# Masked six-head attention with output projection, residual and layer normalisation

A Trainium2 kernel in raw Bass, and a series of changes to it. Each change is traced through the code, then its result is given.

The kernel handles 128 batches in 32 groups of four; every engine runs a prologue, a loop that takes two groups per trip, and a written-out ending. The tensor engine computes Q, K and V from high and low float32r parts, then scores, context and output projection in PSUM. The vector engine does masking, row maxima, 32×32 block turns and statistics, the scalar engine exponentials and PSUM copies, and gpsimd mask biases, probability scaling and normalisation. Probabilities are transposed by a block turn, a store to `p_out` and four block loads into `pT`, except for the last two batches, which the tensor engine transposes. Counting semaphores order all buffers, and `past(eng, sem, n)` waits for n + 1 increments or emits nothing when that value is not positive.

## The inputs

The reference program's inputs, by name, type and shape:

~~~text
x: float32 [128, 128, 384]
adj: bool [128, 128, 128]
L0_gnn_Wq: float32 [384, 384]
L0_gnn_bq: float32 [384]
L0_gnn_Wk: float32 [384, 384]
L0_gnn_bk: float32 [384]
L0_gnn_Wv: float32 [384, 384]
L0_gnn_bv: float32 [384]
L0_gnn_Wf: float32 [384, 384]
L0_gnn_bf: float32 [384]
~~~

## The kernel

This version passes the check below.

~~~python
from contextlib import ExitStack
import concourse.bass as bass
from concourse import mybir
ALU = mybir.AluOpType
ACT = mybir.ActivationFunctionType
AX = mybir.AxisListType
F32 = mybir.dt.float32
F32R = mybir.dt.float32r
U8 = mybir.dt.uint8
P = 128
BATCH = 128
SEQ = 128
HID = 384
HEADS = 6
HEAD = HID // HEADS
KC = HID // P
MATS = HEADS // 2
GROUP = 4
GTOK = GROUP * SEQ
GROUPS = BATCH // GROUP
LAST = GROUPS - 1
TURN = 2
BANK = 512
BLK = 32
BLOCKS = SEQ // BLK
MASKED = -9000000000000000.0
LOWEST = -3.0e38
SCALE = 1.0 / HEAD ** 0.5
EPS = 1e-5
RING = TURN * GROUP
BY_MATMUL = GROUP
BY_SCALAR = tuple(range(BATCH - 8, BATCH - 1))
TURNED_HERE = (BATCH - 2, BATCH - 1)
TURNS = GROUPS // TURN - 1
QK_JOBS = [("q", 0), ("k", 0), ("q", 1), ("k", 1), ("k", 2), ("q", 2)]
CTX_BANKS = (0, 3, 1, 4)
NJ = len(QK_JOBS)
HALF = NJ // 2
WARM_UPS = (10, 4)
DMA = 16
def real(g, count=GROUPS):
    return not isinstance(g, int) or 0 <= g < count
def past(eng, sem, n, per=1):
    value = (n + 1) * per
    if isinstance(value, int) and value <= 0:
        return
    eng.wait_ge(sem, value)
def run_steps(eng, step, first=0, turns=TURNS):
    for g in range(first, TURN):
        step(g // TURN, g % TURN)
    with eng.Fori(1, turns) as i:
        for c in range(TURN):
            step(i, c)
    for g in range(turns * TURN, LAST):
        step(g // TURN, g % TURN)
def attention_block(nc, x, adj, wq, bq, wk, bk, wv, bv, wf, bf, out):
    ctx = ExitStack()
    with ctx:
        def sb(name, shape, dt=F32):
            return ctx.enter_context(nc.sbuf_tensor(name, shape, dt))
        def sem(name):
            return ctx.enter_context(nc.semaphore(name))
        x_in = sb("x_in", [P, RING, HID])
        x_bias = sb("x_bias", [P, RING, HID])
        x_blocks = sb("x_blocks", [P, TURN, KC, GROUP * BLOCKS, BLK])
        xT = sb("xT", [P, GROUP, KC, SEQ])
        xT_hi = sb("xT_hi", [P, TURN, KC, GTOK], F32R)
        xT_lo = sb("xT_lo", [P, TURN, KC, GTOK], F32R)
        w_hi = {m: sb(f"w{m}_hi", [P, KC, HID], F32R) for m in "qkvf"}
        w_lo = {m: sb(f"w{m}_lo", [P, KC, HID], F32R) for m in "qkvf"}
        qT = sb("qT", [P, TURN, MATS, GTOK])
        kT = sb("kT", [P, TURN, MATS, GTOK])
        v_sb = sb("v_sb", [P, RING, HID])
        adj_u8 = sb("adj_u8", [P, TURN, GROUP, SEQ], U8)
        mask_bias = sb("mask_bias", [P, GROUP, SEQ])
        probs = sb("probs", [P, GROUP, HEADS, SEQ])
        row_max = sb("row_max", [P, GROUP, HEADS])
        neg_max = sb("neg_max", [P, GROUP, HEADS])
        row_sum = sb("row_sum", [P, GROUP, HEADS])
        inv_sum = sb("inv_sum", [P, GROUP, HEADS])
        p_turned = sb("p_turned", [P, 2, BLOCKS, HEADS, BLK])
        pT = sb("pT", [P, GROUP, BLOCKS, HEADS, BLK])
        p_out = nc.dram_tensor("p_out", (RING, P, HEADS * SEQ), F32).ap()
        cT_hi = sb("cT_hi", [P, GROUP, KC, SEQ], F32R)
        cT_lo = sb("cT_lo", [P, GROUP, KC, SEQ], F32R)
        y_sb = sb("y_sb", [P, GROUP, HID])
        w_raw = {"q": y_sb[:, 0:KC, :]}
        for m, later in (("v", probs[:, 0:2, :, :].rearrange("p e h k -> p (e h k)")),
                         ("k", probs[:, 2:4, :, :].rearrange("p e h k -> p (e h k)")),
                         ("f", pT[:, :, :, :, :].rearrange("p n a h j -> p (n a h j)"))):
            w_raw[m] = later[:, 0:KC * HID].rearrange("p (c n) -> p c n", n=HID)
        stats = sb("stats", [P, GROUP, 6])
        mean_var = sb("mean_var", [P, 3 * GROUP, 2])
        var_eps = sb("var_eps", [P, 3 * GROUP, 1])
        rstd = sb("rstd", [P, 3 * GROUP, 1])
        scaled_mean = sb("scaled_mean", [P, 3 * GROUP, 1])
        minus_half = sb("minus_half", [P, 1])
        ident = sb("ident", [P, P])
        bq_col = sb("bq_col", [P, KC])
        bk_col = sb("bk_col", [P, KC])
        bv_col = sb("bv_col", [P, KC])
        ones = sb("ones", [P, P])
        bv_rows = sb("bv_rows", [P, KC, HID])
        bf_row = sb("bf_row", [P, HID])
        bias_row = sb("bias_row", [P, HID])
        def ps(name, banks):
            return ctx.enter_context(nc.psum_tensor(name, [P, banks * BANK], F32))
        scores_ps = ps("scores_ps", 6)
        work_ps = [ps("work_ps0", 1), ps("work_ps1", 1)]
        def apart(eng):
            eng.nop(nofuse=True)
        def score_cols(e, h):
            tile = e * MATS + h // 2
            first = (h % 2 * MATS + tile // 4) * BANK + tile % 4 * SEQ
            return slice(first, first + SEQ)
        def ctx_bank(e):
            bank = CTX_BANKS[e]
            return scores_ps[:, bank * BANK:(bank + 1) * BANK]
        bias_bank = scores_ps[:, 5 * BANK:5 * BANK + HID]
        def stats_slot(e, n):
            late = n // GROUP - LAST + 2 if isinstance(n, int) else 0
            return max(late, 0) * GROUP + e
        def y_slot(e, n):
            if isinstance(n, int) and n >= LAST * GROUP:
                return qT[:, 0, :, :].rearrange("p m t -> p (m t)")[:, e * HID:(e + 1) * HID]
            if isinstance(n, int) and n >= (LAST - 1) * GROUP:
                return xT[:, e, :, :].rearrange("p k s -> p (k s)")
            return y_sb[:, e, :]
        def turned_bank(e, half):
            return work_ps[half] if e == GROUP - 1 else scores_ps[:, (2 + half * MATS) * BANK:(3 + half * MATS) * BANK]
        def tokens(e):
            return slice(e * SEQ, (e + 1) * SEQ)
        def chunks(ap):
            return ap[:, 0:HID].rearrange("p (c s) -> p c s", c=KC)
        def by_matmul(n):
            return isinstance(n, int) and n < BY_MATMUL
        def xT_bank(e):
            return scores_ps[:, e * BANK:(e + 1) * BANK]
        def xT_source(e, n):
            return chunks(xT_bank(e)) if by_matmul(n) else xT[:, e, :, :]
        x_loaded = [sem(f"x_loaded{n}") for n in range(RING)]
        x_blocks_loaded = [sem(f"x_blocks_loaded{n}") for n in range(TURN)]
        adj_loaded = [sem(f"adj_loaded{n}") for n in range(TURN)]
        y_stored = [sem(f"y_stored{n}") for n in range(GROUP)]
        p_stored = [sem(f"p_stored{n}") for n in range(2)]
        pT_landed = [sem(f"pT_landed{n}") for n in range(GROUP)]
        wf_loaded = sem("wf_loaded")
        w_part_loaded = {m: [sem(f"w{m}_loaded{k}") for k in range(KC)] for m in "qkv"}
        qk_biases_loaded = sem("qk_biases_loaded")
        vf_biases_loaded = sem("vf_biases_loaded")
        half_ready = sem("half_ready")
        ident_ready = sem("ident_ready")
        w_split = {m: sem(f"w{m}_split") for m in "qkvf"}
        w_hi_ready = {m: sem(f"w{m}_hi_ready") for m in "qkvf"}
        ones_ready = sem("ones_ready")
        bv_scaled = sem("bv_scaled")
        bias_mm = sem("bias_mm")
        bias_row_ready = sem("bias_row_ready")
        scores_done = sem("scores_done")
        pT_done = sem("pT_done")
        pT_copied = sem("pT_copied")
        v_done = sem("v_done")
        out_done = sem("out_done")
        qk_done = sem("qk_done")
        ctx_done = sem("ctx_done")
        xT_done = sem("xT_done")
        cT_split = sem("cT_split")
        xT_split = sem("xT_split")
        x_turned = sem("x_turned")
        blocks_turned = sem("blocks_turned")
        max_found = sem("max_found")
        max_negated = sem("max_negated")
        sum_inverted = sem("sum_inverted")
        y_added = sem("y_added")
        y_stats = sem("y_stats")
        y_aggr = sem("y_aggr")
        var_ready = sem("var_ready")
        cT_hi_ready = sem("cT_hi_ready")
        xT_hi_ready = sem("xT_hi_ready")
        exp_done = sem("exp_done")
        v_copied = sem("v_copied")
        qk_copied = sem("qk_copied")
        masked_ready = sem("masked_ready")
        x_biased = sem("x_biased")
        probs_ready = sem("probs_ready")
        rstd_ready = sem("rstd_ready")
        y_ready = sem("y_ready")
        mean_scaled = sem("mean_scaled")
        scalar_y_ready = sem("scalar_y_ready")
        last_y_ready = sem("last_y_ready")
        def first_of(i, c):
            return (TURN * i + c) * GROUP
        def load_weight_rows(eng, m, w, k):
            eng.dma_start(w_raw[m][:, k, :], w[k * P:(k + 1) * P, :]).then_inc(w_part_loaded[m][k], DMA)
        def load_weight_part(eng, m, w, k):
            cols = slice(k * P, (k + 1) * P)
            eng.dma_start(w_raw[m][:, :, cols], w[:, cols].rearrange("(c p) n -> p c n", p=P)
                          ).then_inc(w_part_loaded[m][k], DMA)
        def part(m, k):
            return (slice(k, k + 1), slice(0, HID)) if m == "v" else (slice(0, KC), slice(k * P, (k + 1) * P))
        def load_bias_column(eng, dst, b, loaded):
            eng.dma_start(dst[:, :], b.rearrange("(c p) -> p c", p=P), allow_slow_non_contiguous=True
                          ).then_inc(loaded, DMA)
        block = ctx.enter_context(nc.Block())
        @block.sync
        def _(sp):
            def load_x(n, slot):
                past(sp, x_biased, n - RING)
                if isinstance(n, int):
                    past(sp, xT_done, min(n - RING, BY_MATMUL - 1))
                sp.dma_start(x_in[:, slot, :], x[bass.ds(n, 1), :, :].rearrange("b p d -> p (b d)")
                             ).then_inc(x_loaded[slot], DMA)
            def load_x_blocks(i, c, moves):
                g, slot = TURN * i + c, c % TURN
                if moves[0] == 0:
                    past(sp, x_turned, (g - 2) * GROUP + GROUP - 1 - BY_MATMUL)
                rows = x[bass.ds(g * GROUP, GROUP), :, :].rearrange("n (a j) d -> j (n a) d", j=BLK)
                for m in moves:
                    k, b = m // BLOCKS, m % BLOCKS
                    first = k * P + b * BLK
                    sp.dma_start(x_blocks[b * BLK:(b + 1) * BLK, slot, k, :, :],
                                 rows[:, :, first:first + BLK]).then_inc(x_blocks_loaded[slot], DMA)
            def load_adj(i, c):
                g, slot = TURN * i + c, c % TURN
                past(sp, masked_ready, (g - 2) * GROUP + GROUP - 1)
                sp.dma_start(adj_u8[:, slot, :, :],
                             adj[bass.ds(g * 2 * (GROUP // 2), GROUP), :, :].rearrange("b q k -> q b k")
                             ).then_inc(adj_loaded[slot], DMA)
            def store_blocks(c, e, n):
                past(sp, blocks_turned, n)
                sp.dma_start(p_out[c * GROUP + e], p_turned[:, e % 2, :, :, :].rearrange("p b h j -> p (b h j)")
                             ).then_inc(p_stored[e % 2], DMA)
            def load_blocks(i, c, e, n):
                past(sp, p_stored[e % 2], 2 * (TURN * i + c) + e // 2, per=DMA)
                past(sp, ctx_done, n - GROUP)
                for b in range(BLOCKS):
                    sp.dma_start(pT[b * BLK:(b + 1) * BLK, e, :, :, :].rearrange("i a h j -> i a (h j)"),
                                 p_out[c * GROUP + e].rearrange("(a i) (b f) -> b i a f", a=BLOCKS, b=BLOCKS)[b]
                                 ).then_inc(pT_landed[e], DMA)
            def store_y(e, n):
                if isinstance(n, int) and n in BY_SCALAR:
                    sp.wait_ge(scalar_y_ready, BY_SCALAR.index(n) + 1)
                elif isinstance(n, int) and n == BATCH - 1:
                    sp.wait_ge(last_y_ready, 1)
                else:
                    past(sp, y_ready, n)
                sp.dma_start(out[bass.ds(n, 1), :, :].rearrange("b p d -> p (b d)"), y_slot(e, n)
                             ).then_inc(y_stored[e], DMA)
            def step(i, c):
                g, n = TURN * i + c, first_of(i, c)
                if real(g + 3) and not by_matmul(n + 3 * GROUP):
                    load_x_blocks(i, c + 3, range(0, 4))
                if real(g - 2):
                    for e in (2, 3):
                        store_y(e, n - 2 * GROUP + e)
                if real(g + 2):
                    load_adj(i, c + 2)
                if real(g + 1) and not by_matmul(n + GROUP):
                    for e in range(GROUP):
                        load_x(n + GROUP + e, (c + 1) % TURN * GROUP + e)
                if real(g):
                    store_blocks(c, 0, n)
                if real(g + 3) and not by_matmul(n + 3 * GROUP):
                    load_x_blocks(i, c + 3, range(4, 8))
                if real(g):
                    load_blocks(i, c, 0, n)
                    store_blocks(c, 1, n + 1)
                if real(g + 3) and not by_matmul(n + 3 * GROUP):
                    load_x_blocks(i, c + 3, range(8, 12))
                if real(g):
                    load_blocks(i, c, 1, n + 1)
                    for e in (2, 3):
                        store_blocks(c, e, n + e)
                        load_blocks(i, c, e, n + e)
                if real(g - 1):
                    for e in (0, 1):
                        store_y(e, n - GROUP + e)
            def beginning():
                load_x(0, 0)
                load_weight_rows(sp, "v", wv, 1)
                for n in range(1, GROUP):
                    load_x(n, n)
                load_weight_part(sp, "k", wk, 0)
                load_bias_column(sp, bq_col, bq, qk_biases_loaded)
                load_bias_column(sp, bk_col, bk, qk_biases_loaded)
                load_weight_part(sp, "k", wk, 1)
                load_weight_part(sp, "q", wq, 2)
                load_bias_column(sp, bv_col, bv, vf_biases_loaded)
                sp.dma_start(bf_row[:, :], bf.rearrange("(a n) -> a n", a=1).broadcast_to([P, HID])
                             ).then_inc(vf_biases_loaded, DMA)
                sp.dma_start(w_raw["f"][:, :, :], wf.rearrange("(c p) n -> p c n", p=P)).then_inc(wf_loaded, DMA)
            def ending():
                n = LAST * GROUP
                store_y(2, n - 2 * GROUP + 2)
                for e in (0, 1):
                    store_blocks(LAST % TURN, e, n + e)
                    load_blocks(LAST // TURN, LAST % TURN, e, n + e)
                store_y(3, n - 2 * GROUP + 3)
                for e in range(GROUP):
                    store_y(e, n - GROUP + e)
                for e in range(GROUP):
                    store_y(e, n + e)
            beginning()
            run_steps(sp, step, -2, TURNS - 1)
            ending()
            for slot in range(GROUP):
                sp.wait_ge(y_stored[slot], DMA * GROUPS)
        @block.tensor
        def _(pe):
            def split_product(dst, pairs, done, n_chunks=KC):
                for k in range(n_chunks):
                    s_hi, s_lo, m_hi, m_lo = pairs(k)
                    nc.tensor.matmul(dst, s_hi, m_hi, start=k == 0, stop=False)
                    nc.tensor.matmul(dst, s_hi, m_lo, start=False, stop=False)
                    last = nc.tensor.matmul(dst, s_lo, m_hi, start=False, stop=k == n_chunks - 1)
                last.then_inc(done, 1)
            def scores(i, c):
                g, n = TURN * i + c, first_of(i, c)
                past(pe, qk_copied, g, per=NJ)
                past(pe, y_added, n - GROUP - 1)
                if isinstance(g, int) and g == 0:
                    pe.wait_ge(xT_split, BY_MATMUL)
                for e in range(GROUP):
                    if isinstance(g, int) and g == 0 and e == 2:
                        pe.wait_ge(bias_row_ready, 1)
                    for h in range(HEADS):
                        rows = slice(h % 2 * HEAD, (h % 2 + 1) * HEAD)
                        last = nc.tensor.matmul(scores_ps[:, score_cols(e, h)], qT[rows, c, h // 2, tokens(e)],
                                                kT[rows, c, h // 2, tokens(e)], start=True, stop=True)
                    last.then_inc(scores_done, 1)
            def ctx_product(i, c, e):
                g, n = TURN * i + c, first_of(i, c) + e
                past(pe, v_copied, n)
                if isinstance(n, int) and n in TURNED_HERE:
                    pe.wait_ge(pT_copied, 2 * (TURNED_HERE.index(n) + 1))
                else:
                    past(pe, pT_landed[e], g, per=BLOCKS * DMA)
                if isinstance(g, int) and g == LAST:
                    past(pe, y_added, n - GROUP)
                else:
                    past(pe, max_found, first_of(i, c) + GROUP + max(e, 1) - (e == 3))
                dst = ctx_bank(e)
                for h in range(HEADS):
                    half = h % 2 * HEAD
                    last = nc.tensor.matmul(dst[half:half + HEAD, h // 2 * SEQ:(h // 2 + 1) * SEQ],
                                            v_sb[:, c % TURN * GROUP + e, h * HEAD:(h + 1) * HEAD],
                                            pT[:, e, :, h, :], start=True, stop=True)
                last.then_inc(ctx_done, 1)
            def out_product(e, n):
                if isinstance(n, int) and n == 0:
                    pe.wait_ge(w_split["f"], KC)
                pe.wait_ge(cT_split, n + 1)
                split_product(ctx_bank(e)[:, 0:HID], lambda k: (
                    cT_hi[:, e, k, :], cT_lo[:, e, k, :], w_hi["f"][:, k, :], w_lo["f"][:, k, :]), out_done)
            def qk_product(i, c, j):
                mat, m = QK_JOBS[j]
                g, n = TURN * i + c, first_of(i, c)
                if isinstance(g, int) and g == 0:
                    pe.wait_ge(w_split[mat], m + 1)
                past(pe, xT_split, n + GROUP - 1)
                if j < 2:
                    past(pe, v_copied, max(n - GROUP, 0) + 2 + j if isinstance(n, int) else n - GROUP + 2 + j)
                else:
                    past(pe, qk_copied, g * NJ + j - 2)
                split_product(work_ps[j % 2][:, :], lambda k: (
                    w_hi[mat][:, k, m * P:(m + 1) * P], w_lo[mat][:, k, m * P:(m + 1) * P],
                    xT_hi[:, c % TURN, k, :], xT_lo[:, c % TURN, k, :]), qk_done)
            def v_operands(c, e):
                return lambda k: (xT_hi[:, c % TURN, k, tokens(e)], xT_lo[:, c % TURN, k, tokens(e)],
                                  w_hi["v"][:, k, :], w_lo["v"][:, k, :])
            def v_product(i, c, e):
                g, n = TURN * i + c, first_of(i, c) + e
                past(pe, xT_split, n)
                if e >= 2:
                    past(pe, v_copied, n - 2)
                elif not isinstance(g, int) or g > 0:
                    past(pe, qk_copied, g * NJ + NJ - 2 + e)
                split_product(work_ps[e % 2][:, 0:HID], v_operands(c, e), v_done)
            def first_v():
                pe.wait_ge(xT_split, 1)
                dst = work_ps[0][:, 0:HID]
                for k in range(KC):
                    x_hi, x_lo, v_hi, v_lo = v_operands(0, 0)(k)
                    pe.wait_ge(w_split["v"], k + 1)
                    nc.tensor.matmul(dst, x_hi, v_hi, start=k == 0, stop=False)
                    nc.tensor.matmul(dst, x_hi, v_lo, start=False, stop=False)
                    last = nc.tensor.matmul(dst, x_lo, v_hi, start=False, stop=k == KC - 1)
                last.then_inc(v_done, 1)
            def transpose_x(n):
                pe.wait_ge(x_loaded[n], DMA)
                past(pe, xT_split, n - GROUP)
                for k in range(KC):
                    last = nc.tensor.transpose(xT_bank(n % GROUP)[:, k * SEQ:(k + 1) * SEQ],
                                               x_in[:, n, k * P:(k + 1) * P], ident[:, :])
                last.then_inc(xT_done, 1)
            def transpose_p(e, n):
                pe.wait_ge(probs_ready, n + 1)
                if e == GROUP - 1:
                    pe.wait_ge(v_copied, n + 1)
                for h in range(HEADS):
                    last = nc.tensor.transpose(turned_bank(e, h // MATS)[:, h % MATS * SEQ:(h % MATS + 1) * SEQ],
                                               probs[:, e, h, :], ident[:, :])
                last.then_inc(pT_done, 1)
            def warm_up(n):
                for _ in range(n):
                    nc.tensor.transpose(work_ps[1][:, 0:P], ident[:, :], ident[:, :])
            def bias_product():
                pe.wait_ge(bv_scaled, KC)
                pe.wait_ge(ones_ready, 1)
                nc.tensor.matmul(bias_bank, ones[:, :], bv_rows[:, KC - 1, :], start=True, stop=True
                                 ).then_inc(bias_mm, 1)
            def step(i, c):
                g, n = TURN * i + c, first_of(i, c)
                scores(i, c)
                for j in range(HALF):
                    qk_product(i, c + 1, j)
                if real(g - 1):
                    for e in range(GROUP):
                        ctx_product(i, c - 1, e)
                for j in range(HALF, NJ):
                    qk_product(i, c + 1, j)
                if real(g - 1):
                    for e in range(GROUP):
                        out_product(e, n - GROUP + e)
                if real(g + 1, LAST):
                    for e in range(GROUP):
                        v_product(i, c + 1, e)
            def ending():
                i, c, n = LAST // TURN, LAST % TURN, LAST * GROUP
                v_product(i, c, 0)
                scores(i, c)
                for e in (1, 2):
                    v_product(i, c, e)
                for e in range(GROUP):
                    ctx_product(i, c - 1, e)
                v_product(i, c, 3)
                for e in range(3):
                    out_product(e, n - GROUP + e)
                transpose_p(2, n + 2)
                out_product(3, n - GROUP + 3)
                transpose_p(3, n + 3)
                for e in range(GROUP):
                    ctx_product(i, c, e)
                for e in range(GROUP):
                    out_product(e, n + e)
            def beginning():
                pe.wait_ge(ident_ready, 2)
                warm_up(WARM_UPS[0])
                transpose_x(0)
                warm_up(WARM_UPS[1])
                transpose_x(1)
                first_v()
                transpose_x(2)
                v_product(0, 0, 1)
                transpose_x(3)
                v_product(0, 0, 2)
                v_product(0, 0, 3)
                for j in range(NJ):
                    qk_product(0, 0, j)
                bias_product()
            beginning()
            run_steps(pe, step)
            ending()
        @block.vector
        def _(dve):
            def split_weight(m, k):
                chunk, cols = part(m, k)
                dve.wait_ge(w_hi_ready[m], k + 1)
                nc.vector.tensor_tensor(w_lo[m][:, chunk, cols], w_raw[m][:, chunk, cols],
                                        w_hi[m][:, chunk, cols].bitcast(F32), ALU.subtract).then_inc(w_split[m], 1)
            def round_last_ctx(e):
                n = (LAST - 1) * GROUP + e
                dve.wait_ge(ctx_done, n + 1)
                past(dve, out_done, n - GROUP)
                nc.vector.tensor_copy(cT_hi[:, e, :, :], chunks(ctx_bank(e))).then_inc(cT_hi_ready, 1)
            def split_ctx(e, n):
                dve.wait_ge(cT_hi_ready, n + 1)
                nc.vector.tensor_tensor(cT_lo[:, e, :, :], chunks(ctx_bank(e)), cT_hi[:, e, :, :].bitcast(F32),
                                        ALU.subtract).then_inc(cT_split, 1)
            def turn_x(i, c, e):
                g, n, slot = TURN * i + c, first_of(i, c) + e, c % TURN
                past(dve, x_blocks_loaded[slot], i + c // TURN - 1 + c % TURN, per=KC * BLOCKS * DMA)
                past(dve, xT_split, n - GROUP)
                nc.vector.transpose(xT[:, e, :, :].rearrange("p k (a j) -> p k a j", a=BLOCKS),
                                    x_blocks[:, slot, :, e * BLOCKS:(e + 1) * BLOCKS, :]).then_inc(x_turned, 1)
            def split_x(c, e, n):
                par, tok = c % TURN, tokens(e)
                past(dve, xT_hi_ready, n)
                nc.vector.tensor_tensor(xT_lo[:, par, :, tok], xT_source(e, n),
                                        xT_hi[:, par, :, tok].bitcast(F32), ALU.subtract).then_inc(xT_split, 1)
            def mask_and_max(e, n):
                past(dve, scores_done, n if e == GROUP - 1 else n + 1)
                past(dve, masked_ready, n)
                past(dve, blocks_turned, n - GROUP)
                apart(dve)
                for h in range(HEADS):
                    last = nc.vector.tensor_tensor_reduce(
                        out=probs[:, e, h, :], in0=scores_ps[:, score_cols(e, h)], in1=mask_bias[:, e, :],
                        scale=SCALE, scalar=LOWEST, op0=ALU.add, op1=ALU.max,
                        accum_out=row_max[:, e, h:h + 1])
                last.then_inc(max_found, 1)
                past(dve, max_found, n)
                nc.vector.tensor_scalar(neg_max[:, e, :], row_max[:, e, :], -1.0, None, ALU.mult
                                        ).then_inc(max_negated, 1)
            def turn_blocks(i, c, e, n):
                past(dve, probs_ready, n)
                past(dve, p_stored[e % 2], 2 * (TURN * i + c) + e // 2 - 1, per=DMA)
                nc.vector.transpose(p_turned[:, e % 2, :, :, :].rearrange("p b h j -> p h b j"),
                                    probs[:, e, :, :].rearrange("p h (b k) -> p h b k", b=BLOCKS)
                                    ).then_inc(blocks_turned, 1)
            def invert_sums(e, n):
                past(dve, exp_done, n)
                past(dve, probs_ready, n - GROUP)
                nc.vector.reciprocal(inv_sum[:, e, :], row_sum[:, e, :]).then_inc(sum_inverted, 1)
            def add_residual(i, c, e, n):
                past(dve, out_done, n)
                past(dve, x_biased, n)
                if not isinstance(n, int) or n < (LAST - 1) * GROUP:
                    past(dve, y_stored[e], TURN * i + c - 1, per=DMA)
                nc.vector.tensor_tensor(y_slot(e, n), ctx_bank(e)[:, 0:HID],
                                        x_bias[:, c % TURN * GROUP + e, :], ALU.add).then_inc(y_added, 1)
            def find_stats(e, n):
                at = stats_slot(e, n)
                past(dve, y_added, n)
                nc.vector.bn_stats(stats[:, e, :], y_slot(e, n)).then_inc(y_stats, 1)
                past(dve, y_stats, n)
                if at < GROUP:
                    past(dve, y_ready, n - GROUP)
                apart(dve)
                nc.vector.bn_aggr(mean_var[:, at, :], stats[:, e, :]).then_inc(y_aggr, 1)
                past(dve, y_aggr, n)
                nc.vector.tensor_scalar(var_eps[:, at, :], mean_var[:, at, 1:2], EPS, None, ALU.add
                                        ).then_inc(var_ready, 1)
            def normalise_last(e, n):
                at = stats_slot(e, n)
                dve.wait_ge(rstd_ready, n + 1)
                nc.vector.tensor_scalar(y_slot(e, n), y_slot(e, n), mean_var[:, at, 0:1], rstd[:, at, 0:1],
                                        ALU.subtract, ALU.mult).then_inc(last_y_ready, 1)
            def step(i, c):
                g, n = TURN * i + c, first_of(i, c)
                for e in range(3):
                    mask_and_max(e, n + e)
                invert_sums(0, n)
                mask_and_max(3, n + 3)
                if real(g + 2):
                    for e in (0, 1):
                        turn_x(i, c + 2, e)
                invert_sums(1, n + 1)
                if real(g + 2):
                    for e in (2, 3):
                        turn_x(i, c + 2, e)
                turn_blocks(i, c, 0, n)
                if real(g - 1):
                    for e in (0, 1):
                        split_ctx(e, n - GROUP + e)
                turn_blocks(i, c, 1, n + 1)
                invert_sums(2, n + 2)
                if real(g - 1):
                    for e in (2, 3):
                        split_ctx(e, n - GROUP + e)
                turn_blocks(i, c, 2, n + 2)
                if real(g - 1):
                    for e in (0, 1):
                        add_residual(i, c - 1, e, n - GROUP + e)
                    find_stats(0, n - GROUP)
                invert_sums(3, n + 3)
                if real(g - 1):
                    find_stats(1, n - GROUP + 1)
                    for e in (2, 3):
                        add_residual(i, c - 1, e, n - GROUP + e)
                turn_blocks(i, c, 3, n + 3)
                if real(g + 2):
                    for e in range(GROUP):
                        split_x(c, e, n + 2 * GROUP + e)
                if real(g - 1):
                    for e in (2, 3):
                        find_stats(e, n - GROUP + e)
            def ending():
                i, c, n = LAST // TURN, LAST % TURN, LAST * GROUP
                for e in range(3):
                    mask_and_max(e, n + e)
                invert_sums(0, n)
                split_ctx(0, n - GROUP)
                mask_and_max(3, n + 3)
                turn_blocks(i, c, 0, n)
                split_ctx(1, n - GROUP + 1)
                invert_sums(1, n + 1)
                round_last_ctx(2)
                split_ctx(2, n - GROUP + 2)
                invert_sums(2, n + 2)
                round_last_ctx(3)
                split_ctx(3, n - GROUP + 3)
                turn_blocks(i, c, 1, n + 1)
                add_residual(i, c - 1, 0, n - GROUP)
                add_residual(i, c - 1, 1, n - GROUP + 1)
                invert_sums(3, n + 3)
                find_stats(0, n - GROUP)
                add_residual(i, c - 1, 2, n - GROUP + 2)
                find_stats(1, n - GROUP + 1)
                add_residual(i, c - 1, 3, n - GROUP + 3)
                find_stats(2, n - GROUP + 2)
                split_ctx(0, n)
                find_stats(3, n - GROUP + 3)
                for e in range(1, GROUP):
                    split_ctx(e, n + e)
                for e in range(GROUP):
                    add_residual(i, c, e, n + e)
                    find_stats(e, n + e)
                normalise_last(3, n + 3)
            def beginning():
                split_weight("v", 0)
                split_x(0, 0, 0)
                split_weight("v", 1)
                split_weight("v", 2)
                for e in range(1, GROUP):
                    split_x(0, e, e)
                split_weight("q", 0)
                split_weight("k", 0)
                split_weight("q", 1)
                for k in range(1, KC):
                    split_weight("k", k)
                split_weight("q", 2)
                dve.wait_ge(wf_loaded, DMA)
                dve.wait_ge(vf_biases_loaded, 2 * DMA)
                nc.vector.tensor_scalar(bv_rows[:, 0, :], w_raw["f"][:, 0, :], bv_col[:, 0:1], None, ALU.mult
                                        ).then_inc(bv_scaled, 1)
                for k in range(1, KC):
                    dve.wait_ge(bv_scaled, k)
                    nc.vector.scalar_tensor_tensor(bv_rows[:, k, :], w_raw["f"][:, k, :], bv_col[:, k:k + 1],
                                                   bv_rows[:, k - 1, :], ALU.mult, ALU.add).then_inc(bv_scaled, 1)
                for k in range(KC):
                    split_weight("f", k)
                for e in range(GROUP):
                    turn_x(0, 1, e)
                for e in range(GROUP):
                    split_x(1, e, GROUP + e)
                dve.wait_ge(bias_mm, 1)
                nc.vector.tensor_tensor(bias_row[:, :], bias_bank, bf_row[:, :], ALU.add
                                        ).then_inc(bias_row_ready, 1)
            beginning()
            run_steps(dve, step)
            ending()
        @block.scalar
        def _(act):
            load_weight_rows(act, "v", wv, 0)
            load_weight_rows(act, "v", wv, 2)
            def round_weight(m, k):
                act.wait_ge(w_part_loaded[m][k], DMA)
                cols = slice(k * P, (k + 1) * P)
                nc.scalar.copy(w_hi[m][:, :, cols], w_raw[m][:, :, cols]).then_inc(w_hi_ready[m], 1)
            def round_x(c, e, n):
                if by_matmul(n):
                    act.wait_ge(xT_done, n + 1)
                else:
                    past(act, x_turned, n - BY_MATMUL)
                    past(act, v_done, n - RING)
                nc.scalar.copy(xT_hi[:, c % TURN, :, tokens(e)], xT_source(e, n)).then_inc(xT_hi_ready, 1)
            def round_ctx(e, n):
                past(act, ctx_done, n)
                past(act, out_done, n - GROUP)
                nc.scalar.copy(cT_hi[:, e, :, :], chunks(ctx_bank(e))).then_inc(cT_hi_ready, 1)
            def exps(e, n, first=0, end=HEADS):
                if first == 0:
                    act.wait_ge(max_negated, n + 1)
                for h in range(first, end):
                    last = nc.scalar.activation(probs[:, e, h, :], probs[:, e, h, :], ACT.Exp,
                                                bias=neg_max[:, e, h:h + 1], scale=1.0,
                                                accum_out=row_sum[:, e, h:h + 1])
                if end == HEADS:
                    last.then_inc(exp_done, 1)
            def copy_v(c, e, n):
                past(act, v_done, n)
                past(act, ctx_done, n - RING)
                nc.scalar.copy(v_sb[:, c % TURN * GROUP + e, :], work_ps[e % 2][:, 0:HID]).then_inc(v_copied, 1)
            def copy_qk(i, c, j):
                mat, m = QK_JOBS[j]
                g = TURN * i + c
                past(act, qk_done, g * NJ + j)
                past(act, scores_done, (g - 2) * GROUP + GROUP - 1)
                dst, col = (qT, bq_col) if mat == "q" else (kT, bk_col)
                nc.scalar.activation(dst[:, c % TURN, m, :], work_ps[j % 2][:, :], ACT.Identity,
                                     bias=col[:, m:m + 1], scale=1.0).then_inc(qk_copied, 1)
            def step(i, c):
                g, n = TURN * i + c, first_of(i, c)
                exps(0, n, end=2)
                copy_qk(i, c + 1, 0)
                exps(0, n, first=2)
                copy_qk(i, c + 1, 1)
                exps(1, n + 1)
                copy_qk(i, c + 1, 2)
                if real(g - 1):
                    for e in (0, 1):
                        round_ctx(e, n - GROUP + e)
                exps(2, n + 2, end=2)
                copy_qk(i, c + 1, 3)
                exps(2, n + 2, first=2)
                copy_qk(i, c + 1, 4)
                if real(g - 1):
                    for e in (2, 3):
                        round_ctx(e, n - GROUP + e)
                exps(3, n + 3)
                copy_qk(i, c + 1, 5)
                if real(g + 2):
                    for e in range(GROUP):
                        round_x(c, e, n + 2 * GROUP + e)
                if real(g + 1, LAST):
                    for e in range(GROUP):
                        copy_v(c + 1, e, n + GROUP + e)
            def normalise_late(e, n):
                at = stats_slot(e, n)
                act.wait_ge(mean_scaled, BY_SCALAR.index(n) + 1)
                nc.scalar.activation(y_slot(e, n), y_slot(e, n), ACT.Identity, bias=scaled_mean[:, at, :],
                                     scale=rstd[:, at, :]).then_inc(scalar_y_ready, 1)
            def copy_pT(e, n):
                act.wait_ge(pT_done, TURNED_HERE.index(n) + 1)
                past(act, ctx_done, n - GROUP)
                for half in range(2):
                    nc.scalar.copy(pT[:, e, :, half * MATS:(half + 1) * MATS, :].rearrange("p a h j -> p h a j"),
                                   turned_bank(e, half)[:, 0:HID].rearrange("p (h a j) -> p h a j", h=MATS, a=BLOCKS)
                                   ).then_inc(pT_copied, 1)
            def ending():
                c, n = LAST % TURN, LAST * GROUP
                copy_v(c, 0, n)
                exps(0, n)
                copy_v(c, 1, n + 1)
                round_ctx(0, n - GROUP)
                exps(1, n + 1)
                round_ctx(1, n - GROUP + 1)
                exps(2, n + 2)
                copy_v(c, 2, n + 2)
                exps(3, n + 3)
                copy_v(c, 3, n + 3)
                for e in (2, 3):
                    copy_pT(e, n + e)
                for e in range(GROUP):
                    round_ctx(e, n + e)
                for m in BY_SCALAR:
                    normalise_late(m % GROUP, m)
            def beginning():
                round_x(0, 0, 0)
                load_weight_part(act, "q", wq, 0)
                load_weight_part(act, "q", wq, 1)
                load_weight_part(act, "k", wk, 2)
                round_x(0, 1, 1)
                round_x(0, 2, 2)
                copy_v(0, 0, 0)
                round_x(0, 3, 3)
                copy_v(0, 1, 1)
                round_weight("q", 0)
                round_weight("k", 0)
                round_weight("q", 1)
                copy_v(0, 2, 2)
                round_weight("k", 1)
                round_weight("k", 2)
                copy_v(0, 3, 3)
                round_weight("q", 2)
                act.wait_ge(qk_biases_loaded, 2 * DMA)
                for j in range(NJ):
                    copy_qk(0, 0, j)
                    if j < GROUP:
                        round_x(1, j, GROUP + j)
            beginning()
            run_steps(act, step)
            ending()
        @block.gpsimd
        def _(pool):
            nc.gpsimd.memset(minus_half[:, :], -0.5).then_inc(half_ready, 1)
            nc.gpsimd.memset(ident[:, :], 0.0).then_inc(ident_ready, 1)
            pool.wait_ge(ident_ready, 1)
            nc.gpsimd.affine_select(out=ident[:, :], in_=ident[:, :], compare_op=ALU.not_equal, fill=1.0,
                                    base=0, pattern=[[-1, P]], channel_multiplier=1).then_inc(ident_ready, 1)
            nc.gpsimd.memset(ones[:, :], 1.0).then_inc(ones_ready, 1)
            for m in "vf":
                for k in range(KC):
                    chunk, cols = part(m, k)
                    if m == "v":
                        pool.wait_ge(w_part_loaded["v"][k], DMA)
                    else:
                        pool.wait_ge(wf_loaded, DMA)
                    nc.gpsimd.tensor_copy(w_hi[m][:, chunk, cols], w_raw[m][:, chunk, cols]
                                          ).then_inc(w_hi_ready[m], 1)
            pool.wait_ge(half_ready, 1)
            def make_mask_bias(i, c, e):
                g, n, par = TURN * i + c, first_of(i, c) + e, c % TURN
                past(pool, adj_loaded[par], i + c // TURN, per=DMA)
                past(pool, max_found, n - GROUP)
                apart(pool)
                nc.gpsimd.tensor_scalar(mask_bias[:, e, :], adj_u8[:, par, e, :], -MASKED / SCALE,
                                        MASKED / SCALE, ALU.mult, ALU.add).then_inc(masked_ready, 1)
            def add_bias(i, c, e, n):
                slot = c * GROUP + e
                past(pool, x_loaded[slot], i, per=DMA)
                past(pool, y_added, n - RING)
                nc.gpsimd.tensor_tensor(x_bias[:, slot, :], x_in[:, slot, :], bias_row[:, :], ALU.add
                                        ).then_inc(x_biased, 1)
            def normalise_y(e, n):
                at = stats_slot(e, n)
                pool.wait_ge(var_ready, n + 1)
                nc.gpsimd.tensor_tensor(rstd[:, at, :], var_eps[:, at, :], minus_half[:, :], ALU.pow
                                        ).then_inc(rstd_ready, 1)
                if isinstance(n, int) and n == BATCH - 1:
                    return
                pool.wait_ge(rstd_ready, n + 1)
                apart(pool)
                if isinstance(n, int) and n in BY_SCALAR:
                    nc.gpsimd.tensor_scalar(scaled_mean[:, at, :], mean_var[:, at, 0:1], rstd[:, at, 0:1], -1.0,
                                            ALU.mult, ALU.mult).then_inc(mean_scaled, 1)
                    return
                nc.gpsimd.tensor_scalar(y_slot(e, n), y_slot(e, n), mean_var[:, at, 0:1], rstd[:, at, 0:1],
                                        ALU.subtract, ALU.mult).then_inc(y_ready, 1)
            def normalise_probs(e, n):
                pool.wait_ge(sum_inverted, n + 1)
                nc.gpsimd.tensor_tensor(probs[:, e, :, :], probs[:, e, :, :],
                                        inv_sum[:, e, :].unsqueeze(2).broadcast_to([P, HEADS, SEQ]), ALU.mult
                                        ).then_inc(probs_ready, 1)
            def step(i, c):
                g, n = TURN * i + c, first_of(i, c)
                if real(g - 2):
                    for e in (2, 3):
                        normalise_y(e, n - 2 * GROUP + e)
                for e in range(3):
                    add_bias(i, c, e, n + e)
                normalise_probs(0, n)
                for e in (0, 1):
                    make_mask_bias(i, c + 1, e)
                add_bias(i, c, 3, n + 3)
                normalise_probs(1, n + 1)
                for e in (2, 3):
                    make_mask_bias(i, c + 1, e)
                for e in (2, 3):
                    normalise_probs(e, n + e)
                if real(g - 1):
                    for e in (0, 1):
                        normalise_y(e, n - GROUP + e)
            def beginning():
                for e in range(GROUP):
                    make_mask_bias(0, 0, e)
                pool.wait_ge(bias_row_ready, 1)
            def ending():
                i, c, n = LAST // TURN, LAST % TURN, LAST * GROUP
                normalise_y(2, n - 2 * GROUP + 2)
                normalise_probs(0, n)
                for e in (0, 1):
                    add_bias(i, c, e, n + e)
                for e in range(1, GROUP):
                    normalise_probs(e, n + e)
                for e in (2, 3):
                    add_bias(i, c, e, n + e)
                normalise_y(3, n - 2 * GROUP + 3)
                for e in range(GROUP):
                    normalise_y(e, n - GROUP + e)
                for e in range(GROUP):
                    normalise_y(e, n + e)
            beginning()
            run_steps(pool, step)
            ending()
_INS = ["x", "adj", "L0_gnn_Wq", "L0_gnn_bq", "L0_gnn_Wk", "L0_gnn_bk", "L0_gnn_Wv", "L0_gnn_bv",
        "L0_gnn_Wf", "L0_gnn_bf"]
def kernel(**inputs):
    import numpy as _np
    import concourse.bacc as _bacc
    from concourse import mybir as _mybir
    from concourse.bass_utils import run_bass_kernel_spmd as _run
    nc = _bacc.Bacc("TRN2", target_bir_lowering=False, num_devices=1)
    arrays, args = {}, []
    for name in _INS:
        a = _np.ascontiguousarray(inputs[name])
        arrays[f"in_{name}"] = a
        args.append(nc.dram_tensor(f"in_{name}", a.shape, _mybir.dt.from_np(a.dtype), kind="ExternalInput").ap())
    out = nc.dram_tensor("out_0", (BATCH, SEQ, HID), F32, kind="ExternalOutput").ap()
    attention_block(nc, *args, out)
    r = _run(nc, [arrays], core_ids=[0])
    return r.results[0]["out_0"]
~~~

## The check

Each version is built for the chip and then run in the instruction-level simulator with its race detector on. The run must end, and the outputs must be finite and agree with the reference within bounds. A version can fail by a data race (a PSUM bank conflict among them), a semaphore race, a deadlock, NaN or inf, wrong values, a read of memory that it has not written, or a refusal by the build. The simulator fills memory that was never written with NaN and refuses most reads of bytes that still belong to an earlier tile.

## Change 1, to the kernel above

~~~diff
--- before.py
+++ after.py
@@ -285,6 +285,7 @@
                 load_bias_column(sp, bk_col, bk, qk_biases_loaded)
                 load_weight_part(sp, "k", wk, 1)
                 load_weight_part(sp, "q", wq, 2)
+                load_x_blocks(0, 1, range(KC * BLOCKS))
                 load_bias_column(sp, bv_col, bv, vf_biases_loaded)
                 sp.dma_start(bf_row[:, :], bf.rearrange("(a n) -> a n", a=1).broadcast_to([P, HID])
                              ).then_inc(vf_biases_loaded, DMA)
~~~

The change makes `beginning` on the sync queue issue all twelve `load_x_blocks` transfers of group 1 ahead of the `bv`, `bf` and `wf` loads. Two things are to be checked: whether every count that `turn_x` awaits on `x_blocks_loaded[1]` is reached only when the group it reads has landed, and whether each write to slot 1 of `x_blocks` is ordered against the `turn_x` reads of that slot.

`turn_x(0, 1, e)` waits for `x_blocks_loaded[1]` at `KC * BLOCKS * DMA` = 192, the count of twelve transfers. Sync's first step has g = -2, i = -1 and c = 0, and its three calls with `c + 3` also load group 1 into slot 1. With the twelve in `beginning` the semaphore rises by 384. So 192 can mix both copies, and the 384 that `turn_x` awaits for group 3 is made of group 1 alone.

The step's first call gives `past` on `x_turned` the index -5, so the value is -4 and no wait is emitted. Between the two transfers of move 0, both into `x_blocks[0:32, 1, 0, :, :]`, sync waits for nothing. The Trainium skill (DMA: Bandwidth & Descriptors) says that data writes on one queue may finish out of order. The second write of slot 1 races the first.

That pair carries equal bytes; the early count for group 3 is what would spoil data. It is met later, because group 3's transfers wait for `x_turned` at 4.

Verdict: it fails with a data race.

Result: the version failed with a data race.

~~~text
RaceCondition: Single-core race (core 0)
WRITE(x_blocks) without proper synchronization with prior op WRITE(x_blocks) that updates x_blocks_loaded1 to 16, but this WRITE only waited on x_blocks_loaded1 >= 0. Both are SDMA packets (numbered per (queue, engine) ring, over the whole run, in the order their producers registered them): prior is packets on HWDGE queue of SP (qSPDynamicHW) engines 0,1,2,3,4,5,6,7,8,9,10,11,12,13,14,15 (#10 on engine 0); current is packets on HWDGE queue of SP (qSPDynamicHW) engines 0,1,2,3,4,5,6,7,8,9,10,11,12,13,14,15 (#25 on engine 0): same ring (engine 0), but no packet from #10 up to (not including) #25 [cut]
[cut]
~~~

## Change 2, to the kernel above

~~~diff
--- before.py
+++ after.py
@@ -803,8 +803,8 @@
                 pool.wait_ge(rstd_ready, n + 1)
                 apart(pool)
                 if isinstance(n, int) and n in BY_SCALAR:
-                    nc.gpsimd.tensor_scalar(scaled_mean[:, at, :], mean_var[:, at, 0:1], rstd[:, at, 0:1], -1.0,
-                                            ALU.mult, ALU.mult).then_inc(mean_scaled, 1)
+                    nc.gpsimd.tensor_tensor(scaled_mean[:, at, :], mean_var[:, at, 0:1], rstd[:, at, :], ALU.mult
+                                            ).then_inc(mean_scaled, 1)
                     return
                 nc.gpsimd.tensor_scalar(y_slot(e, n), y_slot(e, n), mean_var[:, at, 0:1], rstd[:, at, 0:1],
                                         ALU.subtract, ALU.mult).then_inc(y_ready, 1)
~~~

The change computes `scaled_mean` in `normalise_y` as a `tensor_tensor` product of `mean_var` and `rstd`, replacing a `tensor_scalar` that also multiplied by -1.0. Two things are to be checked: whether the `rstd` and `mean_var` values that the product reads are complete when it starts, and whether `scaled_mean` holds the value that `normalise_late` needs as its `bias`.

`normalise_y` begins with `pool.wait_ge(var_ready, n + 1)`. On the vector queue `find_stats` raises `var_ready` from the `tensor_scalar` that follows `past(dve, y_aggr, n)`, so `bn_aggr` has written `mean_var` by then. The `ALU.pow` instruction writes `rstd`, and `pool.wait_ge(rstd_ready, n + 1)` awaits its increment before the product. Batches 120 to 126 use `stats_slot` values 4 to 10, one each, so no other batch overwrites them. Both inputs are complete.

`normalise_late` passes `scaled_mean` as `bias` and `rstd` as `scale` to an `ACT.Identity` activation, which the Trainium skill (ScalarE: Activation LUTs) defines as `scale * in + bias`. The wanted result is (y - mean) * rstd, so the bias has to be -mean * rstd. The new instruction has a single `ALU.mult` and stores +mean * rstd. The activation then gives (y + mean) * rstd, off by 2 * mean * rstd in each row.

Batches below 120 and batch 127 subtract the mean through `ALU.subtract` and stay right; the seven batches 120 to 126 come out wrong.

Verdict: it gives wrong values.

Result: the version gave wrong values.

~~~text
output 0 (128, 128, 384): relative error 2.344e-02 (under 2e-2 is asked for); farthest at (123, 74, 311): 1.851043701171875 for 1.5705077648162842
~~~

## Change 3, to the kernel above

~~~diff
--- before.py
+++ after.py
@@ -289,6 +289,8 @@
                 sp.dma_start(bf_row[:, :], bf.rearrange("(a n) -> a n", a=1).broadcast_to([P, HID])
                              ).then_inc(vf_biases_loaded, DMA)
                 sp.dma_start(w_raw["f"][:, :, :], wf.rearrange("(c p) n -> p c n", p=P)).then_inc(wf_loaded, DMA)
+                for n in range(GROUP, RING):
+                    load_x(n, n)
             def ending():
                 n = LAST * GROUP
                 store_y(2, n - 2 * GROUP + 2)
~~~

The change makes `beginning` on the sync queue issue `load_x` for batches 4 to 7 after the `wf` load. Two things are to be checked: whether each count that `add_bias` awaits on `x_loaded[4]` to `x_loaded[7]` is reached only when the batch it reads has landed, and whether every write to those slots of `x_in` is ordered against the `add_bias` reads.

`add_bias` of batch 4 waits for `x_loaded[4]` at 16, and sync's step g = 0 loads batches 4 to 7 again, so slots 4 to 7 each count one load too many. Batch 12's wait for 32 is met by batch 4's two loads. Another chain covers the reads. Each step issues the next group's `load_x` before `store_blocks(c, 0, n)`, and `turn_blocks(i, c, 2, n + 2)` awaits that store on `p_stored[0]`. The Trainium skill (DMA: Bandwidth & Descriptors) states that an increment lands only after every earlier write from its SDMA engine; these transfers use all 16. `invert_sums(3, n + 3)` follows, `normalise_probs` of that batch awaits it, and the next group's `add_bias` comes after.

The second load of batches 4 to 7 stands behind sync's wait for `x_turned` at 4, hence behind `x_blocks_loaded[1]` at 192. Those block transfers were issued after the first loads and also use 16 engines, so the first writes have landed. Later loads of batch n wait for `x_biased` at n - 7, the read of the slot's previous batch.

Verdict: it passes the check.

Result: the version passed the check.
